# A change to a kernel

A Trainium2 kernel in raw Bass. Each change is traced through the code before it is run; then its result is given, and at the end why.

## The inputs

From the reference program:

~~~python
kernel_name = 'mk_adaln_d2_jaxref_r8_97a993'
~~~

The reference program's inputs, by name, type and shape:

~~~text
L0_attn_seq: float32 [2, 1024, 128]
L0_attn_g_norm: float32 [128]
L0_attn_W_qkv: float32 [128, 3072]
L0_attn_W_out: float32 [1024, 128]
L0_attn_pm: float32 [2, 16, 16, 64]
L0_ffn_gate_w: float32 [64, 128]
L0_ffn_gate_bias: float32 [64]
L0_ffn_Wg: float32 [64, 88, 128]
L0_ffn_Wu: float32 [64, 88, 128]
L0_ffn_Wd: float32 [64, 128, 88]
L0_ffn_Sg: float32 [176, 128]
L0_ffn_Su: float32 [176, 128]
L0_ffn_Sd: float32 [128, 176]
L0_c: float32 [2, 128]
L0_wmod: float32 [128, 768]
L1_attn_norm_w: float32 [128]
L1_attn_op_w: float32 [128, 128]
L1_attn_op_b: float32 [128]
L1_attn_f_in_w: float32 [514, 64]
L1_attn_f_conv_w: float32 [384, 4]
L1_attn_f_conv_b: float32 [384]
L1_attn_f_dt_bias: float32 [2]
L1_attn_f_A_log: float32 [2]
L1_attn_f_D: float32 [2]
L1_attn_f_gnorm_w: float32 [128]
L1_attn_f_outp_w: float32 [64, 128]
L1_attn_b_in_w: float32 [514, 64]
L1_attn_b_conv_w: float32 [384, 4]
L1_attn_b_conv_b: float32 [384]
L1_attn_b_dt_bias: float32 [2]
L1_attn_b_A_log: float32 [2]
L1_attn_b_D: float32 [2]
L1_attn_b_gnorm_w: float32 [128]
L1_attn_b_outp_w: float32 [64, 128]
L1_ffn_w_router: float32 [128, 16]
L1_ffn_b_router: float32 [16]
L1_ffn_w1: float32 [512, 128]
L1_ffn_b1: float32 [512]
L1_ffn_w2: float32 [128, 512]
L1_ffn_b2: float32 [128]
L1_c: float32 [2, 128]
L1_wmod: float32 [128, 768]
~~~

## The kernel

This version passes the check below. Parts that the changes do not touch are left out, as marked.

~~~python
from contextlib import ExitStack
import numpy as np
# ... lines 3 to 8 stand in the diff
AX = mybir.AxisListType
P = 128
BATCH, SEQ = 2, 1024
TOK = BATCH * SEQ
TILES = TOK // P
BLK = 512
BLKS = TOK // BLK
HEADS, DH, SEG, PM = 16, 64, 64, 16
PAIRS = HEADS // 2
KEYS = SEG + PM
ITER = 256
# ... lines 20 to 23 left out
EXPERTS, FF, TOPK, GROUPS, TOPG = 64, 88, 8, 8, 4
GSIZE = EXPERTS // GROUPS
CHUNKS = EXPERTS * FF // P + 2
# ... lines 27 to 33 left out
def alloc(nc, ctx):
    def sb(name, shape, dt=F32):
        return ctx.enter_context(nc.sbuf_tensor(name, shape, dt))
    def ps(name, shape, dt=F32):
        return ctx.enter_context(nc.psum_tensor(name, shape, dt))
    def sem(name):
        return ctx.enter_context(nc.semaphore(name))
    return sb, ps, sem
def stage_modulation(nc, d, g):
    with ExitStack() as ctx:
        sb, ps, sem = alloc(nc, ctx)
# ... lines 45 to 50 left out
        s_c, s_x, s_silu, s_mod, s_dve = sem("m_c"), sem("m_x"), sem("m_silu"), sem("m_mod"), sem("m_dve")
        block = ctx.enter_context(nc.Block())
        @block.sync
        def _(sp):
            sp.dma_start(ct[:, :, :], d["ct"]).then_inc(s_c, 16)
            sp.dma_start(wmod[:, :, :], d["wmod"]).then_inc(s_c, 16)
            sp.dma_start(g.X[:, :], d["xT"]).then_inc(s_x, 16)
            sp.dma_start(g.ident[:, :], d["ident"]).then_inc(s_x, 16)
            sp.dma_start(g.center[:, :], d["center"]).then_inc(s_x, 16)
            sp.dma_start(g.vecs[:, :], d["vecs"]).then_inc(s_x, 16)
            sp.wait_ge(s_x, 64)
        @block.scalar
        def _(act):
            act.wait_ge(s_c, 32)
            nc.scalar.activation(st[:, :, :], ct[:, :, :], ACT.Silu).then_inc(s_silu, 1)
        @block.tensor
        def _(pe):
            pe.wait_ge(s_silu, 1)
            for layer in range(2):
                for v in range(6):
                    mm = nc.tensor.matmul(mp[:, layer, v, :], wmod[:, layer, v * P:(v + 1) * P],
                                          st[:, layer, :], start=True, stop=True)
            mm.then_inc(s_mod, 1)
        @block.vector
        def _(dve):
# ... lines 76 to 83 left out
            nc.vector.tensor_scalar(mag[:, :, :, :], gates, -1.0, None, ALU.mult).then_inc(s_dve, 1)
            nc.vector.tensor_scalar(sgn[:, :, :, :], gates, 0.0, 2.0, ALU.is_ge, ALU.mult).then_inc(s_dve, 1)
# ... lines 86 to 91 left out
            nc.vector.tensor_tensor(gates, mag[:, :, :, :], sgn[:, :, :, :], ALU.mult).then_inc(s_dve, 1)
def stage_norm(nc, g, tag, layer, half, rms=None):
    norms = 2 if rms else 1
    scale, shift = (1, 0) if half == 0 else (4, 3)
    with ExitStack() as ctx:
        sb, ps, sem = alloc(nc, ctx)
        D = sb(tag + "D", [P, TOK])
        SQ = sb(tag + "SQ", [P, norms, TOK])
# ... lines 100 to 107 left out
        s_eps, s_cent, s_dcopy = sem(tag + "eps"), sem(tag + "cent"), sem(tag + "dcopy")
        s_sq, s_ms, s_root, s_inv, s_diag = (sem(tag + n) for n in ("sq", "ms", "root", "inv", "diag"))
        s_r, s_xn, s_h, s_u = (sem(tag + n) for n in ("r", "xn", "h", "u"))
        block = ctx.enter_context(nc.Block())
        TB = BLK // P
        def cols(b):
            return slice(b * BLK, (b + 1) * BLK)
        @block.tensor
        def _(pe):
            def mean_square(n, b):
# ... lines 118 to 120 left out
                for t in range(TB * b, TB * b + TB):
                    mm = nc.tensor.matmul(ms_ps[:, b % 2, t:t + 1], SQ[:, n, t * P:(t + 1) * P], g.mean_col[:, :],
# ... lines 123 to 206 left out
def stage_attention(nc, d, g):
    with ExitStack() as ctx:
        sb, ps, sem = alloc(nc, ctx)
# ... lines 210 to 215 left out
        identb = sb("identb", [P, P], BF16)
# ... lines 217 to 224 left out
        PR = sb("PR", [P, 4, QG, KEYS])
        PT = sb("PT", [KEYS, 2, QG, P])
        OT = sb("OT", [P, 2, PAIRS, ITER])
# ... lines 228 to 232 left out
        s_w, s_pm, s_g = sem("a_w"), sem("a_pm"), sem("a_g")
        s_qk, s_mul, s_add = sem("a_qk"), sem("a_mul"), sem("a_add")
        s_v, s_vev = sem("a_v"), sem("a_vev")
        s_sc, s_mx, s_sub, s_exp, s_sum, s_rc, s_pr = (sem("a_" + n) for n in ("sc", "mx", "sub", "exp", "sum", "rc", "pr"))
        s_tr, s_ptev, s_av, s_oev, s_y, s_yev = (sem("a_" + n) for n in ("tr", "ptev", "av", "oev", "y", "yev"))
# ... lines 238 to 249 left out
        block = ctx.enter_context(nc.Block())
        @block.sync
        def _(sp):
            for dst, src in ((wqk[:, :, :, :], d["wqk"]), (wv[:, :], d["wv"]), (wo[:, :, :], d["wo"]), (cs[:, :], d["cs"]),
                             (pmk[:, :, :], d["pmk"]), (maskb[:, :], d["maskb"]), (identb[:, :], d["identb"])):
                sp.dma_start(dst, src).then_inc(s_w, 16)
            for par in range(2):
                for seg in range(SEGS):
                    sp.dma_start(V[SEG:KEYS, par, seg, :], d["pmv"]).then_inc(s_w, 16)
        LOADS = 16 * (7 + 2 * SEGS)
        @block.tensor
        def _(pe):
            def scores(it, par, u):
                sp_, hh, odd = u // 4, (u // 2) % 2, u % 2
# ... lines 264 to 268 left out
                for j in range(QG):
                    for s in range(2):
                        mm = nc.tensor.matmul(
# ... lines 272 to 276 left out
            def transposes(U, u):
# ... lines 278 to 280 left out
                for j in range(QG):
                    mm = nc.tensor.transpose(pt_bank[0:KEYS, u % 2, j, :], PR[:, u % 4, j, :], g.ident[:, :])
                mm.then_inc(s_tr, 1)
            def values(U, u, it, par):
                sp_, hh, odd = u // 4, (u // 2) % 2, u % 2
# ... lines 286 to 290 left out
                for j in range(QG):
                    head = 2 * (QG * hh + j) + odd
                    for s in range(2):
                        mm = nc.tensor.matmul(o_bank[DH * odd:DH * (odd + 1), j, SEG * s:SEG * (s + 1)],
# ... lines 295 to 297 left out
            def project_qk(n, par, i):
                first = isinstance(n, int) and n == 0 and i < 2
                if not first:
                    pe.wait_ge(s_mul, n * G16 + i - 1)
                for swapped in range(2):
                    mm = nc.tensor.matmul(qk_bank[:, i % 2, swapped * ITER:(swapped + 1) * ITER], wqk[:, i, swapped, :], Gb[:, par, :],
                                          start=True, stop=True)
                mm.then_inc(s_qk, 1)
            def project_v(n, par, v):
                if not (isinstance(n, int) and n == 0 and v == 0):
                    pe.wait_ge(s_vev, n * VH + v)
                seg, half = v // 2, v % 2
                nc.tensor.matmul(v_bank[0:SEG, :], Gb[:, par, SEG * seg:SEG * (seg + 1)], wv[:, 512 * half:512 * (half + 1)],
                                 start=True, stop=True).then_inc(s_v, 1)
            def project_out(it, par, vdone):
                pe.wait_ge(s_oev, (it + 1) * (UNITS // 2))
                pe.wait_ge(s_vev, vdone)
                for hp in range(PAIRS):
                    mm = nc.tensor.matmul(v_bank[:, 0:ITER], wo[:, hp, :], OT[:, par, hp, :],
                                          start=(hp == 0), stop=(hp == PAIRS - 1))
                mm.then_inc(s_y, 1)
            def first():
# ... lines 320 to 326 left out
            def body(it, par, which):
# ... lines 328 to 359 left out
        def _(dve):
# ... lines 361 to 388 left out
            def first():
                load_block(0, 0)
                dve.wait_ge(s_w, LOADS)
# ... lines 392 to 396 left out
            def body(it, par, which):
                if which != "last":
                    load_block(it + 1, 1 - par)
                for u in range(UNITS):
                    softmax_a(it, u)
                    if which != "last":
                        rope(it + 1, 2 * u)
                    softmax_b(it, u)
                    if which != "last":
                        rope(it + 1, 2 * u + 1)
            loops(dve, body, first, noop)
        @block.gpsimd
        def _(pool):
# ... lines 410 to 420 left out
            def normalise(it, u):
                pool.wait_ge(s_rc, it * UNITS + u + 1)
                nc.gpsimd.tensor_tensor(PR[:, u % 4, :, :], PR[:, u % 4, :, :],
                                        RC[:, u % 2, :].unsqueeze(2).broadcast_to([P, QG, KEYS]), ALU.mult).then_inc(s_pr, 1)
            def first():
                for i in range(G16):
                    add(0, 0, i)
            def body(it, par, which):
                for u in range(UNITS):
                    if which != "last":
                        add(it + 1, 1 - par, 2 * u)
                    normalise(it, u)
                    if which != "last":
                        add(it + 1, 1 - par, 2 * u + 1)
            loops(pool, body, first, noop)
        @block.scalar
        def _(act):
# ... lines 438 to 441 left out
            def take_pt(U, u):
                act.wait_ge(s_tr, U + 1)
                if not (isinstance(U, int) and U < 2):
                    act.wait_ge(s_av, U - 1)
                nc.scalar.activation(PT[:, u % 2, :, :], pt_bank[0:KEYS, u % 2, :, :], ACT.Copy).then_inc(s_ptev, 1)
            def take_v(n, par, v):
                act.wait_ge(s_v, n * VH + v + 1)
                if not (isinstance(n, int) and n < 2):
                    act.wait_ge(s_av, (n - 2) * UNITS + (UNITS // 2 if v < VH // 2 else UNITS))
                nc.scalar.activation(V[0:SEG, par, v // 2, 512 * (v % 2):512 * (v % 2 + 1)], v_bank[0:SEG, :],
                                     ACT.Copy).then_inc(s_vev, 1)
            def take_o(U, u, it, par):
                act.wait_ge(s_av, U + 1)
                act.wait_ge(s_y, it + 1)
                sp_, hh = u // 4, (u // 2) % 2
                nc.scalar.activation(OT[:, par, QG * hh:QG * (hh + 1), P * sp_:P * (sp_ + 1)], o_bank[:, :, :],
                                     ACT.Copy).then_inc(s_oev, 1)
            def take_y(it):
                act.wait_ge(s_y, it + 3)
                nc.scalar.activation(g.Y[:, bass.ds(it * ITER, ITER)], v_bank[:, 0:ITER], ACT.Copy).then_inc(s_yev, 1)
            def first():
                for v in range(VH):
                    take_v(0, 0, v)
            def body(it, par, which):
                for u in range(UNITS):
                    old = not (which == "first" and u < 2)
                    pu, pit, ppar = (u - 2, it, par) if u >= 2 else (u + UNITS - 2, it - 1, 1 - par)
                    if old:
                        take_pt(pit * UNITS + pu, pu)
                    exponent(it, u)
                    if u == 2 and which != "first":
                        take_y(it - 1)
                    if which != "last":
                        take_v(it + 1, 1 - par, u)
                    if old and pu % 2:
                        take_o(pit * UNITS + pu, pu, pit, ppar)
            def tail():
                it = ITERS - 1
                for u in (UNITS - 2, UNITS - 1):
                    take_pt(it * UNITS + u, u)
                take_o(it * UNITS + UNITS - 1, UNITS - 1, it, 1)
                take_y(it)
            loops(act, body, first, tail)
def stage_route(nc, d, g):
    with ExitStack() as ctx:
# ... lines 487 to 493 stand in the diff
        GA, GR = sb("GA", [P, TILES, GROUPS + 8 - TOPG]), sb("GR", [P, TILES, GROUPS + 8 - TOPG])
# ... lines 495 to 513 stand in the diff
                    mm.then_inc(s_lg, 1)
# ... lines 515 to 536 stand in the diff
            def step(ins, wait=True):
                nonlocal n
                ins.then_inc(s_v, 1)
                n += 1
                if wait:
                    dve.wait_ge(s_v, n)
            def grouped(t):
                return t[:, :, :].rearrange("p t (a b) -> p (t a) b", b=GSIZE)
            def per_group(t):
                return t[:, :, :].rearrange("p t a -> p (t a)")
            def over_group(t):
# ... lines 548 to 556 stand in the diff
            step(nc.vector.tensor_tensor(grouped(EQ), grouped(SF), over_group(M1), ALU.is_equal))
            step(nc.vector.tensor_reduce(per_group(CNT), grouped(EQ), AX.X, ALU.add))
            step(nc.vector.scalar_tensor_tensor(out=LOW[:, :, :], in0=EQ[:, :, :], scalar=-BIG, in1=SF[:, :, :],
                                                op0=ALU.mult, op1=ALU.add))
            step(nc.vector.tensor_reduce(per_group(M2), grouped(LOW), AX.X, ALU.max))
            step(nc.vector.tensor_scalar(CNT[:, :, :], CNT[:, :, :], 2.0, -BIG, ALU.is_lt, ALU.mult))
            step(nc.vector.tensor_tensor(CNT[:, :, :], CNT[:, :, :], M1[:, :, :], ALU.add))
            step(nc.vector.tensor_tensor(M2[:, :, :], M2[:, :, :], CNT[:, :, :], ALU.max))
            step(nc.vector.tensor_tensor(GA[:, :, 0:GROUPS], M1[:, :, :], M2[:, :, :], ALU.add))
            for t in range(TILES):
                step(nc.vector.max(T8[:, t, :], GA[:, t, :]), wait=(t == TILES - 1))
            for t in range(TILES):
                step(nc.vector.match_replace(GR[:, t, :], T8[:, t, :], GA[:, t, :], -4 * BIG), wait=(t == TILES - 1))
# ... lines 570 to 572 left out
            for t in range(TILES):
                step(nc.vector.max(T8[:, t, :], LOW[:, t, :]), wait=(t == TILES - 1))
            for t in range(TILES):
                step(nc.vector.match_replace(EQ[:, t, :], T8[:, t, :], LOW[:, t, :], -4 * BIG), wait=(t == TILES - 1))
            step(nc.vector.scalar_tensor_tensor(out=SF[:, :, :], in0=EQ[:, :, :], scalar=-4 * BIG, in1=SC[:, :, :],
                                                op0=ALU.is_equal, op1=ALU.mult))
            step(nc.vector.tensor_reduce(WS[:, :], SF[:, :, :], AX.X, ALU.add))
            step(nc.vector.tensor_scalar(WS[:, :], WS[:, :], 1e-20, None, ALU.add))
# ... lines 581 to 611 stand in the diff
                    for k in range(RING):
# ... lines 613 to 707 stand in the diff
DIRS = 2
def stage_mamba_project(nc, d, g, m):
    with ExitStack() as ctx:
        sb, ps, sem = alloc(nc, ctx)
        U2 = sb("U2", [P, DIRS, BATCH, W2])
        wx = sb("wx", [P, DIRS, 3 * P])
        cw = sb("cw", [P, DIRS, 2, 3 * P])
# ... lines 715 to 725 left out
        s_w, s_u2, s_pad, s_wc, s_dt, s_v, s_act, s_job, s_ev, s_sum = (
            sem("p_" + n) for n in ("w", "u2", "pad", "wc", "dt", "v", "act", "job", "ev", "sum"))
# ... lines 728 to 730 left out
        block = ctx.enter_context(nc.Block())
# ... lines 732 to 737 left out
        def _(sp):
            for dst, src in ((wx[:, :, :], d["wxbc"]), (cw[:, :, :, :], d["cw"]), (wz[:, :, :], d["wz"]), (wdt[:, :], d["wdt"]),
                             (cb[:, :, :], d["cb"]), (dtb[:, :], d["dtb"]), (al[:, :], d["alog"]), (m.tri[:, :, :], d["tri"])):
                sp.dma_start(dst, src).then_inc(s_w, 16)
            for b in range(BATCH):
                t0 = b * SEQ
                for dst, src in ((U2[0:HD, 0, b, 3:3 + SEQ], g.U[0:HD, t0:t0 + SEQ]),
                                 (U2[HD:P, 0, b, 4:3 + SEQ], g.U[0:HD, t0:t0 + SEQ - 1]),
                                 (U2[0:HD, 1, b, 0:SEQ], g.U[HD:P, t0:t0 + SEQ]),
                                 (U2[HD:P, 1, b, 0:SEQ - 1], g.U[HD:P, t0 + 1:t0 + SEQ])):
                    sp.dma_start(dst, src).then_inc(s_u2, 16)
        @block.gpsimd
        def _(pool):
            nc.gpsimd.memset(U2[0:HD, 0, :, 0:3], 0.0).then_inc(s_pad, 1)
            nc.gpsimd.memset(U2[HD:P, 0, :, 0:4], 0.0).then_inc(s_pad, 1)
            nc.gpsimd.memset(U2[0:HD, 1, :, SEQ:W2], 0.0).then_inc(s_pad, 1)
            nc.gpsimd.memset(U2[HD:P, 1, :, SEQ - 1:W2], 0.0).then_inc(s_pad, 1)
        @block.tensor
        def _(pe):
            pe.wait_ge(s_w, 128)
            for t in range(TILES):
                mm = nc.tensor.matmul(dt_ps[:, t, :], g.U[:, t * P:(t + 1) * P], wdt[:, :], start=True, stop=True)
            mm.then_inc(s_dt, 1)
# ... lines 761 to 763 left out
            def job(b, h, j, J):
                dr, c = j // 4, j % 4
                pe.wait_ge(s_ev, J + 1)
                base = dr * BATCH * W2 + SHIFT[dr]
                flat = U2[:, :, :, :].rearrange("p a b c -> p (a b c)")
                if c < 3:
                    for q in range(2):
                        mm = nc.tensor.matmul(job_ps[:, j % 4, :], wc[:, dr, q, c * P:(c + 1) * P],
                                              flat[:, bass.ds(b * W2 + h * BLK + (base + q * FAR[dr]), BLK)],
                                              start=(q == 0), stop=(q == 1))
                else:
                    mm = nc.tensor.matmul(job_ps[:, j % 4, :], wz[:, dr, :],
                                          flat[:, bass.ds(b * W2 + h * BLK + base, BLK)], start=True, stop=True)
                mm.then_inc(s_job, 1)
            blocks(pe, job)
            pe.wait_ge(s_v, PROJECT_STEPS)
# ... lines 780 to 786 left out
        def _(act):
            act.sem_inc(s_ev, 4)
            act.wait_ge(s_w, 128)
            nc.scalar.activation(A[:, :], al[:, :], ACT.Exp).then_inc(s_act, 1)
            act.wait_ge(s_v, 3)
            nc.scalar.activation(E[:, :, :], NV[:, :, :], ACT.Exp).then_inc(s_act, 1)
            act.wait_ge(s_v, 4)
            nc.scalar.activation(LN[:, :, :], W1[:, :, :], ACT.Ln).then_inc(s_act, 1)
            nc.scalar.preload_act_table(ACT.Silu)
            def job(b, h, j, J):
# ... lines 797 to 799 left out
                if c < 3:
                    nc.scalar.activation(m.XBC[:, dr, c, at], job_ps[:, j % 4, :], ACT.Silu, bias=cb[:, dr, c:c + 1]).then_inc(s_ev, 1)
                else:
                    nc.scalar.activation(m.SZ[:, dr, at], job_ps[:, j % 4, :], ACT.Silu).then_inc(s_ev, 1)
# ... lines 804 to 807 left out
        def _(dve):
            n = 0
            def step(ins):
                nonlocal n
                ins.then_inc(s_v, 1)
                n += 1
                dve.wait_ge(s_v, n)
            dve.wait_ge(s_w, 128)
            for dr in range(DIRS):
                mm = nc.vector.tensor_tensor(wc[:, dr, :, :], cw[:, dr, :, :],
# ... lines 818 to 839 left out
def stage_mamba_scan(nc, g, m):
    SEQS, STEPS = DIRS * BATCH, SEQ // P
    with ExitStack() as ctx:
        sb, ps, sem = alloc(nc, ctx)
# ... lines 844 to 856 left out
        (s_z, s_cp, s_ar, s_t, s_d, s_ed, s_bt, s_gm, s_dx, s_ds, s_mt, s_y, s_y1, s_y2, s_h1, s_h2, s_yt, s_yev) = (
            sem("s_" + n) for n in ("z", "cp", "ar", "t", "d", "ed", "bt", "gm", "dx", "ds", "mt", "y", "y1", "y2", "h1",
                                    "h2", "yt", "yev"))
        block = ctx.enter_context(nc.Block())
        def early(U, n=2):
            return isinstance(U, int) and U < n
# ... lines 863 to 868 left out
            def step(i):
                for q in range(SEQS):
                    body(i, q, i * SEQS + q)
# ... lines 872 to 882 left out
        def _(act):
            nc.scalar.preload_act_table(ACT.Exp)
            def body(i, q, U):
                dr = q // BATCH
                if not early(U):
                    act.wait_ge(s_y, U - 1)
                nc.scalar.activation(CP[:, q % 2, :, :], m.XBC[:, dr, :, at(i, q)], ACT.Copy).then_inc(s_cp, 1)
                act.wait_ge(s_d, U + 1)
                if not early(U):
                    act.wait_ge(s_mt, U - 1)
                nc.scalar.activation(ED[:, q % 2, :, :], d_ps[:, q % 2, 0:2, :], ACT.Exp).then_inc(s_ed, 1)
                nc.scalar.activation(BT[:, q % 2, :], d_ps[:, q % 2, 2, :], ACT.Copy).then_inc(s_bt, 1)
                if not early(U):
                    take_y(*back(i, q, 2), U - 2)
            def take_y(i, q, U):
                act.wait_ge(s_yt, U + 1)
                nc.scalar.activation(m.YB[:, q // BATCH, at(i, q)], yt_ps[:, q % 2, 0, :], ACT.Copy).then_inc(s_yev, 1)
            def tail():
                for n in (1, 0):
                    i, q = back(*LAST, n)
                    take_y(i, q, i * SEQS + q)
            units(act, body, tail)
        @block.gpsimd
        def _(pool):
            def body(i, q, U):
                dr = q // BATCH
                if not early(U):
                    pool.wait_ge(s_d, U - 1)
                shape = [P, 2, P]
                nc.gpsimd.tensor_tensor(AR[:, q % 2, :, :], m.tri[:, 2 * dr, :].unsqueeze(1).broadcast_to(shape),
                                        m.AA[:, bass.ds(tile(i, q), 1), 2 * dr:2 * dr + 2].rearrange("p o h -> p h o")
                                        .broadcast_to(shape), ALU.mult).then_inc(s_ar, 1)
            units(pool, body, lambda: None)
        @block.tensor
        def _(pe):
# ... lines 918 to 948 left out
            def body(i, q, U):
                phase1(i, q, U)
                if not early(U, 1):
                    phase2(*back(i, q, 1), U - 1)
                if not early(U):
                    turn(*back(i, q, 2), U - 2)
# ... lines 955 to 962 left out
        def _(dve):
            nc.vector.memset(HST[:, :, :, :], 0.0).then_inc(s_z, 1)
            def body(i, q, U):
# ... lines 966 to 996 left out
def stage_mamba_output(nc, d, g, m):
    with ExitStack() as ctx:
        sb, ps, sem = alloc(nc, ctx)
# ... lines 1000 to 1002 left out
        SQ = sb("oSQ", [P, 2, BLK])
# ... lines 1004 to 1009 left out
        s_w, s_e, s_g1, s_g2, s_sq, s_ms, s_st, s_r, s_dg, s_b, s_yn, s_cat, s_cc, s_o, s_out = (
# ... lines 1011 to 1013 left out
        def cols(n):
            return slice((n // 2) * BLK, (n // 2 + 1) * BLK)
        block = ctx.enter_context(nc.Block())
        @block.sync
        def _(sp):
            sp.dma_start(wp[:, :, :], d["wp"]).then_inc(s_w, 16)
            sp.dma_start(op[:, :], d["opT"]).then_inc(s_w, 16)
        @block.tensor
        def _(pe):
            pe.wait_ge(s_w, 32)
            for n in range(ITEMS + 2):
                if n < ITEMS:
# ... lines 1026 to 1028 left out
                    for t in range(4):
                        mm = nc.tensor.matmul(ms_ps[:, n % 2, t:t + 1], SQ[:, n % 2, t * P:(t + 1) * P], g.mean_col[:, :],
# ... lines 1031 to 1103 left out
        sb, _, _ = alloc(nc, ctx)
# ... lines 1105 to 1107 left out
        m.tri = sb("tri", [P, 4, P])
# ... lines 1109 to 1113 left out
def stage_ffn(nc, d, g, out):
    CH = HID1 // P
    with ExitStack() as ctx:
        sb, ps, sem = alloc(nc, ctx)
        wr, br = sb("wr", [P, BLOCKS16]), sb("br", [P, BLOCKS16])
        w1, b1, w2 = sb("w1", [P, HID1]), sb("b1", [P, CH]), sb("w2", [P, CH, P])
        sel, identb = sb("fsel", [BLOCKS16, HID1], BF16), sb("fidentb", [P, P], BF16)
        shape = [P, TILES, BLOCKS16]
        V, MX, SM, RC = sb("fV", shape), sb("fMX", [P, TILES]), sb("fSM", [P, TILES]), sb("fRC", [P, TILES])
        PA, PR = sb("PA", [P, TILES, BLOCKS16 + FTOP]), sb("fPR", [P, TILES, BLOCKS16 + FTOP])
        T8, MK = sb("fT8", [P, TILES, 8]), sb("MK", shape, BF16)
        MKT = sb("MKT", [BLOCKS16, TOK], BF16)
        HR = sb("HR", [P, CH, TOK])
        lg = ps("flg", [P, 512])
        mt_ps = ps("mt_ps", [BLOCKS16, 8, P], BF16)
        h_ps, mb_ps, y_ps = ps("fh", [P, 2, BLK]), ps("fmb", [P, 2, BLK]), ps("fy", [P, 2, BLK])
        s_w, s_lg, s_v, s_exp, s_mt, s_mev, s_h, s_hr, s_mb, s_hm, s_y, s_yb, s_x, s_out = (
            sem("f_" + n) for n in ("w", "lg", "v", "exp", "mt", "mev", "h", "hr", "mb", "hm", "y", "yb", "x", "out"))
        JOBS = BLKS * CH
        def cols(b):
            return slice(b * BLK, (b + 1) * BLK)
        block = ctx.enter_context(nc.Block())
        @block.sync
        def _(sp):
            for dst, src in ((wr[:, :], d["wr"]), (br[:, :], d["br"]), (w1[:, :], d["w1T"]), (b1[:, :], d["b1"]), (w2[:, :, :], d["w2T"]),
                             (sel[:, :], d["self"]), (identb[:, :], d["identb"])):
                sp.dma_start(dst, src).then_inc(s_w, 16)
            for b in range(BLKS):
                sp.wait_ge(s_x, b + 1)
                sp.dma_start(out[:, cols(b)], g.X[:, cols(b)]).then_inc(s_out, 16)
            sp.wait_ge(s_out, 16 * BLKS)
        @block.tensor
        def _(pe):
            pe.wait_ge(s_w, 112)
            for t in range(TILES):
                mm = nc.tensor.matmul(lg[:, t * BLOCKS16:(t + 1) * BLOCKS16], g.H[:, t * P:(t + 1) * P], wr[:, :],
# ... lines 1150 to 1157 left out
            for half in range(2):
                if half:
                    pe.wait_ge(s_mev, 1)
                for t in range(8):
                    mm = nc.tensor.transpose(mt_ps[:, t, :], MK[:, 8 * half + t, :], identb[:, :])
                mm.then_inc(s_mt, 1)
            for J in range(JOBS + 1):
# ... lines 1165 to 1170 left out
                if J >= 1:
# ... lines 1172 to 1176 left out
                    mm = nc.tensor.matmul(y_ps[:, b % 2, :], w2[:, c, :], HR[:, c, cols(b)], start=(c == 0), stop=(c == CH - 1))
# ... lines 1178 to 1180 left out
        def _(act):
            nc.scalar.preload_act_table(ACT.Exp)
            act.wait_ge(s_w, 112)
            for J in range(JOBS):
                if J == 4:
                    act.wait_ge(s_v, 4)
                    nc.scalar.activation(V[:, :, :], V[:, :, :], ACT.Exp).then_inc(s_exp, 1)
                act.wait_ge(s_h, J + 1)
                nc.scalar.activation(HR[:, J % CH, cols(J // CH)], h_ps[:, J % 2, :], ACT.Relu,
                                     bias=b1[:, J % CH:J % CH + 1]).then_inc(s_hr, 1)
            for half in range(2):
                act.wait_ge(s_mt, half + 1)
                nc.scalar.activation(MKT[:, half * SEQ:(half + 1) * SEQ].rearrange("e (t k) -> e t k", t=8),
                                     mt_ps[:, :, :], ACT.Copy).then_inc(s_mev, 1)
            for b in range(BLKS):
                act.wait_ge(s_y, b + 1)
                nc.scalar.activation(g.Y[:, cols(b)], y_ps[:, b % 2, :], ACT.Identity, bias=g.vec["b2"]).then_inc(s_yb, 1)
        @block.vector
        def _(dve):
            n = 0
            def step(ins, wait=True):
                nonlocal n
                ins.then_inc(s_v, 1)
                n += 1
                if wait:
                    dve.wait_ge(s_v, n)
            over = lambda t: t[:, :].unsqueeze(2).broadcast_to(shape)
            dve.wait_ge(s_lg, 1)
# ... lines 1209 to 1219 left out
            for t in range(TILES):
                step(nc.vector.max(T8[:, t, :], PA[:, t, :]), wait=(t == TILES - 1))
            for t in range(TILES):
                step(nc.vector.match_replace(PR[:, t, :], T8[:, t, :], PA[:, t, :], -1.0), wait=(t == TILES - 1))
            step(nc.vector.tensor_scalar(MK[:, :, :], PR[:, :, 0:BLOCKS16], -1.0, None, ALU.is_equal))
            assert n == FFN_STEPS, n
            for J in range(JOBS):
# ... lines 1227 to 1229 left out
                nc.vector.tensor_tensor(at, at, mb_ps[:, J % 2, :], ALU.mult).then_inc(s_hm, 1)
            for b in range(BLKS):
                batch = b * BLK // SEQ
                dve.wait_ge(s_yb, b + 1)
                nc.vector.scalar_tensor_tensor(out=g.X[:, cols(b)], in0=g.Y[:, cols(b)],
                                               scalar=g.mod[:, 1, 5, batch:batch + 1], in1=g.X[:, cols(b)],
                                               op0=ALU.mult, op1=ALU.add).then_inc(s_x, 1)
FFN_STEPS = 43
def stage_residual(nc, g, layer, which):
    with ExitStack() as ctx:
        block = ctx.enter_context(nc.Block())
        @block.vector
        def _(dve):
            for b in range(BATCH):
                cols = slice(b * SEQ, (b + 1) * SEQ)
                nc.vector.scalar_tensor_tensor(out=g.X[:, cols], in0=g.Y[:, cols], scalar=g.mod[:, layer, which, b:b + 1],
                                               in1=g.X[:, cols], op0=ALU.mult, op1=ALU.add)
# ... lines 1247 to 1249 left out
        sb, _, _ = alloc(nc, ctx)
        g = Shared()
        g.X, g.H, g.U, g.Y = (sb(n, [P, TOK]) for n in ("X", "H", "U", "Y"))
        g.mod, g.vecs = sb("mod", [P, 2, 6, BATCH]), sb("vecs", [P, len(VECS)])
        g.ident, g.center, g.ones = (sb(n, [P, P]) for n in ("ident", "center", "ones"))
# ... lines 1255 to 1268 left out
def constants():
    def bits(a):
        return np.ascontiguousarray((np.ascontiguousarray(a, np.float32).view(np.uint32) >> 16).astype(np.uint16))
    inv = (1.0 / np.float32(10000.0) ** (np.arange(0, DH, 2, dtype=np.float32) / np.float32(DH))).astype(np.float32)
    ang = np.repeat(np.arange(SEQ, dtype=np.float32)[:, None] * inv, 2, axis=-1)
    sign = np.where(np.arange(DH) % 2 == 0, np.float32(-1), np.float32(1))
    cs = np.stack([np.cos(ang), np.sin(ang) * sign])
    cs = np.tile(cs.transpose(2, 1, 0), (2, BATCH, 1))
    cs = cs.reshape(P, ITERS, ITER, 2).transpose(0, 1, 3, 2).reshape(P, -1)
    i, j = np.arange(P)[:, None] % SEG, np.arange(KEYS)[None, :]
# ... lines 1279 to 1299 stand in the diff
    L["ct"] = np.stack([a["L0_c"].T, a["L1_c"].T], 1)
    L["wmod"] = np.stack([a["L0_wmod"], a["L1_wmod"]], 1)
    L["vecs"] = np.stack([a["L0_attn_g_norm"], a["L1_attn_norm_w"], a["L1_attn_op_b"], a["L1_ffn_b2"],
                          a["L1_attn_f_gnorm_w"], a["L1_attn_b_gnorm_w"],
                          np.repeat(a["L1_attn_f_D"], HD), np.repeat(a["L1_attn_b_D"], HD)], 1)
    w = a["L0_attn_W_qkv"]
    qk = w[:, 0:2 * HEADS * DH].reshape(P, 2 * PAIRS, P)
    L["wqk"] = np.stack([qk, qk.reshape(P, 2 * PAIRS, P // 2, 2)[..., ::-1].reshape(P, 2 * PAIRS, P)], 2)
    L["wv"] = w[:, 2 * HEADS * DH:]
    L["wo"] = a["L0_attn_W_out"].reshape(PAIRS, P, P).transpose(1, 0, 2)
    pm = a["L0_attn_pm"]
    L["pmk"] = pm[0].reshape(PAIRS, 2, PM, DH).transpose(1, 3, 0, 2).reshape(P, PAIRS, PM)
    L["pmv"] = pm[1].transpose(1, 0, 2).reshape(PM, HEADS * DH)
    L["gateT"] = a["L0_ffn_gate_w"].T
    L["gbias"] = np.broadcast_to(a["L0_ffn_gate_bias"], (P, EXPERTS))
    def hidden(e, s):
        s = np.concatenate([s.reshape(2, FF, P), np.zeros((2, P - FF, P), s.dtype)], 1)
        return np.concatenate([e.reshape(-1, P), s.reshape(-1, P)]).reshape(CHUNKS, P, P)
# ... lines 1318 to 1324 stand in the diff
    L["wz"] = np.stack([np.concatenate([m[:, 0:P], np.zeros((HD, P), m.dtype)]) for m in inw], 1)
    wdt = np.zeros((P, 4), np.float32)
    wdt[0:HD, 0:2], wdt[HD:P, 2:4] = inw[0][:, 4 * P:], inw[1][:, 4 * P:]
    L["wdt"] = wdt
    cw = [a[f"L1_attn_{k}_conv_w"].T for k in dirs]
    L["cw"] = np.stack([np.stack([np.repeat(m[[3 - 2 * q, 2 - 2 * q]], HD, axis=0) for q in range(2)], 1) for m in cw], 1)
    L["cb"] = np.stack([a[f"L1_attn_{k}_conv_b"].reshape(3, P).T for k in dirs], 1)
    L["dtb"] = np.broadcast_to(np.concatenate([a[f"L1_attn_{k}_dt_bias"] for k in dirs]), (P, 4))
    L["alog"] = np.broadcast_to(np.concatenate([a[f"L1_attn_{k}_A_log"] for k in dirs]), (P, 4))
    L["wp"] = np.stack([a[f"L1_attn_{k}_outp_w"].T for k in dirs], 1)
    L["opT"] = a["L1_attn_op_w"].T
    L["wr"] = a["L1_ffn_w_router"]
    L["br"] = np.broadcast_to(a["L1_ffn_b_router"], (P, BLOCKS16))
    L["w1T"] = a["L1_ffn_w1"].T
    L["b1"] = a["L1_ffn_b1"].reshape(HID1 // P, P).T
    L["w2T"] = a["L1_ffn_w2"].T.reshape(HID1 // P, P, P).transpose(1, 0, 2)
    return {k: np.ascontiguousarray(v) for k, v in L.items()}
# ... lines 1342 to 1348 stand in the diff
    d = {n: ap.bitcast(BF16) if arrays[n].dtype == np.uint16 else ap for n, ap in aps.items()}
    out = nc.dram_tensor("out_xT", (P, TOK), F32, kind="ExternalOutput").ap()
    program(nc, d, out)
    r = run_bass_kernel_spmd(nc, [{f"in_{n}": a for n, a in arrays.items()}], core_ids=[0])
    return np.ascontiguousarray(r.results[0]["out_xT"].T).reshape(BATCH, SEQ, P)
~~~

## The check

Each version is built for the chip and then run in the instruction-level simulator with its race detector on. The run must end, and the outputs must be finite and agree with the reference within bounds. A version can fail by a data race, a semaphore race, a deadlock, NaN or inf, wrong values, a read of memory that it has not written, or a refusal by the build. The simulator fills memory that was never written with NaN and refuses most reads of bytes that still belong to an earlier tile.

## Change 1, to the kernel above

~~~diff
--- before.py
+++ after.py
@@ -3,6 +3,7 @@
 import concourse.bass as bass
 from concourse import mybir
 F32 = mybir.dt.float32
+F32R = mybir.dt.float32r
 BF16 = mybir.dt.bfloat16
 ALU = mybir.AluOpType
 ACT = mybir.ActivationFunctionType
@@ -487,7 +488,6 @@
         sb, ps, sem = alloc(nc, ctx)
         gate = sb("gate", [P, EXPERTS])
         gbias = sb("gbias", [P, EXPERTS])
-        identb = sb("ridentb", [P, P], BF16)
         shape = [P, TILES, EXPERTS]
         SC, SF, EQ, LOW = sb("SC", shape), sb("SF", shape), sb("EQ", shape), sb("LOW", shape)
         M1, CNT, M2 = (sb(n, [P, TILES, GROUPS]) for n in ("M1", "CNT", "M2"))
@@ -495,19 +495,19 @@
         T8 = sb("T8", [P, TILES, 8])
         GM = sb("GM", [P, TILES, GROUPS])
         WS, WR = sb("WS", [P, TILES]), sb("WR", [P, TILES])
-        SP = sb("SP", [P, TILES, 2, P], BF16)
+        RH = sb("RH", [P, TILES, EXPERTS], F32R)
+        SP = sb("SP", [P, TILES, 2, EXPERTS])
         lg = ps("lg", [P, 2, TILES // 2, EXPERTS])
-        rt = ps("rt", [P, 2, 2, 4, P], BF16)
-        s_w, s_lg, s_sig, s_v, s_tr, s_ev = (sem("r_" + n) for n in ("w", "lg", "sig", "v", "tr", "ev"))
+        rt = ps("rt", [P, 2, 4, P])
+        s_w, s_lg, s_sig, s_v, s_tr, s_ev, s_hh = (sem("r_" + n) for n in ("w", "lg", "sig", "v", "tr", "ev", "hh"))
         block = ctx.enter_context(nc.Block())
         @block.sync
         def _(sp):
             sp.dma_start(gate[:, :], d["gateT"]).then_inc(s_w, 16)
             sp.dma_start(gbias[:, :], d["gbias"]).then_inc(s_w, 16)
-            sp.dma_start(identb[:, :], d["identb"]).then_inc(s_w, 16)
         @block.tensor
         def _(pe):
-            pe.wait_ge(s_w, 48)
+            pe.wait_ge(s_w, 32)
             for t in range(TILES):
                 mm = nc.tensor.matmul(lg[:, t // 8, t % 8, :], g.H[:, t * P:(t + 1) * P], gate[:, :], start=True, stop=True)
                 if t % 8 == 7:
@@ -515,22 +515,29 @@
             pe.wait_ge(s_v, ROUTE_STEPS)
             for q in range(TILES // 4):
                 if q >= 2:
-                    pe.wait_ge(s_ev, 2 * (q - 1))
-                for part in range(2):
-                    for t in range(4):
-                        mm = nc.tensor.transpose(rt[:, q % 2, part, t, :], SP[:, 4 * q + t, part, :], identb[:, :])
+                    pe.wait_ge(s_ev, q - 1)
+                for t in range(4):
+                    mm = nc.tensor.transpose(rt[:, q % 2, t, :], SP[:, 4 * q + t, :, :], g.ident[:, :])
                 mm.then_inc(s_tr, 1)
+        @block.gpsimd
+        def _(pool):
+            for b in range(BLKS):
+                cols = slice(b * BLK, (b + 1) * BLK)
+                pool.wait_ge(s_hh, b + 1)
+                nc.gpsimd.tensor_tensor(g.Hl[:, cols], g.H[:, cols], g.Hh[:, cols], ALU.subtract)
         @block.scalar
         def _(act):
             nc.scalar.preload_act_table(ACT.Sigmoid)
             for h in range(2):
                 act.wait_ge(s_lg, h + 1)
                 nc.scalar.activation(SC[:, 8 * h:8 * h + 8, :], lg[:, h, :, :], ACT.Sigmoid).then_inc(s_sig, 1)
+            for b in range(BLKS):
+                cols = slice(b * BLK, (b + 1) * BLK)
+                nc.scalar.activation(g.Hh[:, cols], g.H[:, cols], ACT.Copy).then_inc(s_hh, 1)
             for q in range(TILES // 4):
                 act.wait_ge(s_tr, q + 1)
-                for part in range(2):
-                    nc.scalar.activation(g.RT[:, part, q * BLK:(q + 1) * BLK].rearrange("p (t k) -> p t k", t=4),
-                                         rt[:, q % 2, part, :, :], ACT.Copy).then_inc(s_ev, 1)
+                nc.scalar.activation(g.RT[:, q * BLK:(q + 1) * BLK].rearrange("p (t k) -> p t k", t=4),
+                                     rt[:, q % 2, :, :], ACT.Copy).then_inc(s_ev, 1)
         @block.vector
         def _(dve):
             n = 0
@@ -548,9 +555,7 @@
                 return per_group(t).unsqueeze(2).broadcast_to([P, TILES * GROUPS, GSIZE])
             for k in range(8 - TOPG):
                 step(nc.vector.memset(GA[:, :, GROUPS + k:GROUPS + k + 1], BIG * (k + 1)), wait=False)
-            step(nc.vector.memset(SP[:, :, 1, EXPERTS:P], 0.0))
-            step(nc.vector.memset(SP[:, :, 1, EXPERTS:EXPERTS + 1], 1.0))
-            dve.wait_ge(s_w, 48)
+            dve.wait_ge(s_w, 32)
             dve.wait_ge(s_sig, 2)
             step(nc.vector.tensor_tensor(SF[:, :, :], SC[:, :, :], gbias[:, :].unsqueeze(1).broadcast_to(shape), ALU.add))
             step(nc.vector.tensor_reduce(per_group(M1), grouped(SF), AX.X, ALU.max))
@@ -581,31 +586,34 @@
             step(nc.vector.reciprocal(WR[:, :], WS[:, :]))
             step(nc.vector.tensor_scalar(WR[:, :], WR[:, :], 2.5, None, ALU.mult))
             step(nc.vector.tensor_tensor(SF[:, :, :], SF[:, :, :], WR[:, :].unsqueeze(2).broadcast_to(shape), ALU.mult))
-            step(nc.vector.tensor_copy(SP[:, :, 0, 0:EXPERTS], SF[:, :, :]))
-            step(nc.vector.tensor_tensor(SF[:, :, :], SF[:, :, :], SP[:, :, 0, 0:EXPERTS], ALU.subtract))
-            step(nc.vector.tensor_copy(SP[:, :, 0, EXPERTS:P], SF[:, :, :]))
-            step(nc.vector.tensor_tensor(SF[:, :, :], SF[:, :, :], SP[:, :, 0, EXPERTS:P], ALU.subtract))
-            step(nc.vector.tensor_copy(SP[:, :, 1, 0:EXPERTS], SF[:, :, :]))
+            step(nc.vector.tensor_copy(RH[:, :, :], SF[:, :, :]))
+            step(nc.vector.tensor_copy(SP[:, :, 0, :], RH[:, :, :]), wait=False)
+            step(nc.vector.tensor_tensor(SP[:, :, 1, :], SF[:, :, :], RH[:, :, :], ALU.subtract))
             assert n == ROUTE_STEPS, n
-ROUTE_STEPS = 94
+ROUTE_STEPS = 90
 def stage_experts(nc, d, g):
-    RING, TBS = 4, 2
+    RING, TBS, LAG = 4, 2, 2
     LOOPS, REST = CHUNKS // RING, CHUNKS % RING
+    ALL = 2 * CHUNKS
     with ExitStack() as ctx:
         sb, ps, sem = alloc(nc, ctx)
-        W = sb("W", [P, RING, 3, P])
-        SEL = sb("SEL", [P, RING, 2, P], BF16)
-        zero = sb("zero", [P, P], BF16)
-        SG, TT, HH = (sb(n, [P, 2, BLK]) for n in ("SG", "TT", "HH"))
+        W = sb("W", [P, RING, 4, P])
+        WH = sb("WH", [P, RING, 4, P], F32R)
+        WL = sb("WL", [P, RING, 3, P], F32R)
+        zero = sb("zero", [P, BLK], BF16)
+        SG, TT = (sb(n, [P, 2, BLK]) for n in ("SG", "TT"))
+        HH = sb("HH", [P, 4, BLK])
+        HHh, HHl = (sb(n, [P, 4, BLK], F32R) for n in ("HHh", "HHl"))
         g_ps, u_ps, rb_ps, acc = (ps(n, [P, 2, BLK]) for n in ("g_ps", "u_ps", "rb_ps", "acc"))
         s_ld = [sem(f"e_ld{k}") for k in range(RING)]
-        s_z, s_g, s_u, s_rb, s_silu, s_t, s_hh, s_down, s_out = (
-            sem("e_" + n) for n in ("z", "g", "u", "rb", "silu", "t", "hh", "down", "out"))
-        def runs(eng, body, end):
+        s_z, s_wh, s_wl, s_g, s_u, s_rb, s_silu, s_t, s_hh, s_hi, s_lo, s_down, s_out = (
+            sem("e_" + n) for n in ("z", "wh", "wl", "g", "u", "rb", "silu", "t", "hh", "hi", "lo", "down", "out"))
+        def runs(eng, body):
             for half in range(2):
                 n0 = half * CHUNKS
                 def one(i, k):
-                    body(half, i * RING + (n0 + k), (n0 + k) % RING, i + (n0 + k) // RING, isinstance(i, int) and i + k == 0)
+                    body(half, i * RING + (n0 + k), (n0 + k) % RING, i + (n0 + k) // RING,
+                         i * RING + k if isinstance(i, int) else None)
                 for k in range(RING):
                     one(0, k)
                 with eng.Fori(1, LOOPS) as i:
@@ -613,95 +621,134 @@
                         one(i, k)
                 for k in range(REST):
                     one(LOOPS, k)
-                end(half)
         def cols(half, tb):
             return slice((half * TBS + tb) * BLK, (half * TBS + tb + 1) * BLK)
-        def early(U):
-            return isinstance(U, int) and U < 2
+        def early(U, n):
+            return isinstance(U, int) and U < n
+        def shared(c):
+            return c is not None and c >= CHUNKS - 2
         block = ctx.enter_context(nc.Block())
         @block.sync
         def _(sp):
-            def body(half, n, slot, uses, first):
-                if not (isinstance(n, int) and n < RING):
-                    sp.wait_ge(s_down, (n - (RING - 1)) * TBS)
-                chunk = n - half * CHUNKS
-                sp.dma_start(W[:, slot, :, :].rearrange("p a b -> p (a b)"),
-                             d["w3"][bass.ds(chunk, 1), :, :].rearrange("o p n -> (o p) n")).then_inc(s_ld[slot], 16)
-                sp.dma_start(SEL[:, slot, :, :].rearrange("p a b -> p (a b)"),
-                             d["sel"][bass.ds(chunk, 1), :, :].rearrange("o p n -> (o p) n")).then_inc(s_ld[slot], 16)
-            runs(sp, body, lambda half: None)
+            def body(half, n, k, uses, c):
+                if not early(n, RING):
+                    sp.wait_ge(s_wl, n - (RING - 1))
+                sp.dma_start(W[:, k, :, :].rearrange("p a b -> p (a b)"),
+                             d["w4"][bass.ds(n - half * CHUNKS, 1), :, :].rearrange("o p n -> (o p) n")).then_inc(s_ld[k], 16)
+            runs(sp, body)
+        @block.gpsimd
+        def _(pool):
+            def body(half, n, k, uses, c):
+                pool.wait_ge(s_wh, n + 1)
+                nc.gpsimd.tensor_tensor(WL[:, k, :, :], W[:, k, 0:3, :], WH[:, k, 0:3, :], ALU.subtract).then_inc(s_wl, 1)
+            runs(pool, body)
         @block.tensor
         def _(pe):
-            def down(U, slot, tb):
-                pe.wait_ge(s_hh, U + 1)
-                nc.tensor.matmul(acc[:, tb, :], W[:, slot, 2, :], HH[:, tb, :], start=False, stop=False,
-                                 skip_group_check=True).then_inc(s_down, 1)
+            def three(out, k, w, hi, lo, start, stop):
+                nc.tensor.matmul(out, WH[:, k, w, :], hi, start=start, stop=False, skip_group_check=True)
+                nc.tensor.matmul(out, WH[:, k, w, :], lo, start=False, stop=False, skip_group_check=True)
+                return nc.tensor.matmul(out, WL[:, k, w, :], hi, start=False, stop=stop, skip_group_check=True)
+            def down(U, k, tb):
+                j = (2 * k + tb) % 4
+                pe.wait_ge(s_lo, U + 1)
+                three(acc[:, tb, :], k, 2, HHh[:, j, :], HHl[:, j, :], False, False).then_inc(s_down, 1)
             def open_sums(half):
                 if half == 0:
                     pe.wait_ge(s_z, 1)
                 else:
                     pe.wait_ge(s_out, TBS)
                 for tb in range(TBS):
-                    nc.tensor.matmul(acc[:, tb, :], zero[:, :], g.RT[:, 0, 0:BLK], start=True, stop=False,
-                                     skip_group_check=True)
-            def body(half, n, slot, uses, first):
+                    nc.tensor.matmul(acc[:, tb, :], zero[:, 0:P], zero[:, :], start=True, stop=False, skip_group_check=True)
+            def body(half, n, k, uses, c):
                 for tb in range(TBS):
                     U = n * TBS + tb
                     if tb == 0:
-                        pe.wait_ge(s_ld[slot], (uses + 1) * 32)
-                    if not early(U):
+                        pe.wait_ge(s_wh, n + 1)
+                        pe.wait_ge(s_wl, n + 1)
+                    hi, lo = g.Hh[:, cols(half, tb)], g.Hl[:, cols(half, tb)]
+                    if not early(U, 2):
                         pe.wait_ge(s_silu, U - 1)
-                    nc.tensor.matmul(g_ps[:, tb, :], W[:, slot, 0, :], g.H[:, cols(half, tb)], start=True, stop=True).then_inc(s_g, 1)
-                    if not early(U):
+                    three(g_ps[:, tb, :], k, 0, hi, lo, True, True).then_inc(s_g, 1)
+                    if not early(U, 2):
                         pe.wait_ge(s_t, U - 1)
-                    nc.tensor.matmul(u_ps[:, tb, :], W[:, slot, 1, :], g.H[:, cols(half, tb)], start=True, stop=True).then_inc(s_u, 1)
-                    if not early(U):
-                        pe.wait_ge(s_hh, U - 1)
-                    for part in range(2):
-                        mm = nc.tensor.matmul(rb_ps[:, tb, :], SEL[:, slot, part, :], g.RT[:, part, cols(half, tb)],
-                                              start=(part == 0), stop=(part == 1))
-                    mm.then_inc(s_rb, 1)
-                    if first and tb == 0:
+                    three(u_ps[:, tb, :], k, 1, hi, lo, True, True).then_inc(s_u, 1)
+                    if shared(c):
+                        pe.sem_inc(s_rb, 1)
+                    else:
+                        if not early(U, 2):
+                            pe.wait_ge(s_hh, U - 1)
+                        nc.tensor.matmul(rb_ps[:, tb, :], WH[:, k, 3, :], g.RT[:, cols(half, tb)],
+                                         start=True, stop=True).then_inc(s_rb, 1)
+                    if c == 1 and tb == 0:
                         open_sums(half)
-                    else:
-                        down(U - 1, slot if tb else (slot - 1) % RING, 1 - tb)
-            def end(half):
-                down((half + 1) * CHUNKS * TBS - 1, ((half + 1) * CHUNKS - 1) % RING, 1)
-            runs(pe, body, end)
+                    if not early(U, LAG):
+                        down(U - LAG, (k - 1) % RING, tb)
+            runs(pe, body)
+            for tb in range(TBS):
+                down((ALL - 1) * TBS + tb, (ALL - 1) % RING, tb)
         @block.scalar
         def _(act):
             nc.scalar.preload_act_table(ACT.Silu)
-            def body(half, n, slot, uses, first):
-                for tb in range(TBS):
-                    U = n * TBS + tb
-                    act.wait_ge(s_g, U + 1)
-                    if not early(U):
-                        act.wait_ge(s_t, U - 1)
-                    nc.scalar.activation(SG[:, tb, :], g_ps[:, tb, :], ACT.Silu).then_inc(s_silu, 1)
-            def end(half):
+            def round_weights(n, k, uses):
+                act.wait_ge(s_ld[k], (uses + 1) * 16)
+                if not early(n, RING):
+                    act.wait_ge(s_down, (n - (RING - 1)) * TBS)
+                nc.scalar.activation(WH[:, k, :, :], W[:, k, :, :], ACT.Copy).then_inc(s_wh, 1)
+            def high(U, j):
+                act.wait_ge(s_hh, U + 1)
+                if not early(U, 4):
+                    act.wait_ge(s_down, U - 3)
+                nc.scalar.activation(HHh[:, j, :], HH[:, j, :], ACT.Copy).then_inc(s_hi, 1)
+            def take_sums(half):
                 act.wait_ge(s_down, (half + 1) * CHUNKS * TBS)
                 for tb in range(TBS):
                     nc.scalar.activation(g.Y[:, cols(half, tb)], acc[:, tb, :], ACT.Copy).then_inc(s_out, 1)
-            runs(act, body, end)
+            def body(half, n, k, uses, c):
+                for tb in range(TBS):
+                    U, j = n * TBS + tb, (2 * k + tb) % 4
+                    act.wait_ge(s_g, U + 1)
+                    if not early(U, 2):
+                        act.wait_ge(s_t, U - 1)
+                    nc.scalar.activation(SG[:, tb, :], g_ps[:, tb, :], ACT.Silu).then_inc(s_silu, 1)
+                    if not early(U, 1):
+                        high(U - 1, (j - 1) % 4)
+                    if tb == 0 and c == 1 and half == 1:
+                        take_sums(0)
+                if not (isinstance(n, int) and n == ALL - 1):
+                    round_weights(n + 1, (k + 1) % RING, uses + (1 if k == RING - 1 else 0))
+            round_weights(0, 0, 0)
+            runs(act, body)
+            high(ALL * TBS - 1, 3)
+            take_sums(1)
         @block.vector
         def _(dve):
             nc.vector.memset(zero[:, :], 0.0).then_inc(s_z, 1)
-            def body(half, n, slot, uses, first):
+            def low(U, j):
+                dve.wait_ge(s_hi, U + 1)
+                if not early(U, 4):
+                    dve.wait_ge(s_down, U - 3)
+                nc.vector.tensor_tensor(HHl[:, j, :], HH[:, j, :], HHh[:, j, :], ALU.subtract).then_inc(s_lo, 1)
+            def body(half, n, k, uses, c):
                 for tb in range(TBS):
-                    U = n * TBS + tb
+                    U, j = n * TBS + tb, (2 * k + tb) % 4
                     dve.wait_ge(s_silu, U + 1)
                     dve.wait_ge(s_u, U + 1)
                     nc.vector.tensor_tensor(TT[:, tb, :], SG[:, tb, :], u_ps[:, tb, :], ALU.mult).then_inc(s_t, 1)
+                    if not early(U, 1):
+                        low(U - 1, (j - 1) % 4)
                     dve.wait_ge(s_t, U + 1)
-                    dve.wait_ge(s_rb, U + 1)
-                    if not early(U):
-                        dve.wait_ge(s_down, U - 1)
-                    nc.vector.tensor_tensor(HH[:, tb, :], TT[:, tb, :], rb_ps[:, tb, :], ALU.mult).then_inc(s_hh, 1)
-            runs(dve, body, lambda half: None)
+                    if shared(c):
+                        nc.vector.tensor_copy(HH[:, j, :], TT[:, tb, :]).then_inc(s_hh, 1)
+                    else:
+                        dve.wait_ge(s_rb, U + 1)
+                        nc.vector.tensor_tensor(HH[:, j, :], TT[:, tb, :], rb_ps[:, tb, :], ALU.mult).then_inc(s_hh, 1)
+            runs(dve, body)
+            low(ALL * TBS - 1, 3)
 def stage_moe(nc, d, g):
     with ExitStack() as ctx:
         sb, _, _ = alloc(nc, ctx)
-        g.RT = sb("RT", [P, 2, TOK], BF16)
+        g.RT = sb("RT", [P, TOK], F32R)
+        g.Hh, g.Hl = sb("Hh", [P, TOK], F32R), sb("Hl", [P, TOK], F32R)
         stage_route(nc, d, g)
         stage_experts(nc, d, g)
 W2 = SEQ + CONVPAD
@@ -1279,21 +1326,17 @@
     mask = np.where((j >= SEG) | (j <= i), 0.0, -BIG)
     r, c = np.arange(P)[:, None], np.arange(P)[None, :]
     tri = np.stack([r <= c, r > c, r >= c, r < c], axis=1)
-    sel = np.zeros((CHUNKS, P, 2, P), np.float32)
-    for ch in range(CHUNKS):
-        for p in range(P):
-            if ch < CHUNKS - 2:
-                e = (ch * P + p) // FF
-                sel[ch, e, 0, p] = sel[ch, EXPERTS + e, 0, p] = sel[ch, e, 1, p] = 1
-            elif p < FF:
-                sel[ch, EXPERTS, 1, p] = 1
+    sel = np.zeros((CHUNKS, P, P), np.float32)
+    for ch in range(CHUNKS - 2):
+        e = (ch * P + np.arange(P)) // FF
+        sel[ch, e, np.arange(P)] = sel[ch, EXPERTS + e, np.arange(P)] = 1
     self_ = np.repeat(np.eye(BLOCKS16, dtype=np.float32), FBLK, axis=1)
     eye = np.eye(P, dtype=np.float32)
     f = lambda a: np.ascontiguousarray(a, np.float32)
     return {"cs": f(cs), "maskb": bits(np.tile(mask, (1, QG))), "identb": bits(eye), "ident": eye,
-            "center": f(eye - np.float32(1 / P)), "tri": f(tri), "sel": bits(sel.reshape(CHUNKS, P, 2 * P)),
+            "center": f(eye - np.float32(1 / P)), "tri": f(tri), "sel": f(sel),
             "self": bits(self_)}
-def layouts(x):
+def layouts(x, sel):
     a = {k: np.asarray(v) for k, v in x.items()}
     L = {}
     L["xT"] = a["L0_attn_seq"].reshape(TOK, P).T
@@ -1318,7 +1361,7 @@
     wg = hidden(a["L0_ffn_Wg"], a["L0_ffn_Sg"]).transpose(0, 2, 1)
     wu = hidden(a["L0_ffn_Wu"], a["L0_ffn_Su"]).transpose(0, 2, 1)
     wd = hidden(a["L0_ffn_Wd"].transpose(0, 2, 1), a["L0_ffn_Sd"].T)
-    L["w3"] = np.stack([wg, wu, wd], 2).reshape(CHUNKS, P, 3 * P)
+    L["w4"] = np.stack([wg, wu, wd, sel], 2).reshape(CHUNKS, P, 4 * P)
     dirs = ("f", "b")
     inw = [a[f"L1_attn_{k}_in_w"].T for k in dirs]
     L["wxbc"] = np.stack([np.concatenate([m[:, P:4 * P]] * 2, 0) for m in inw], 1)
@@ -1342,7 +1385,8 @@
 def kernel(**inputs):
     import concourse.bacc as bacc
     from concourse.bass_utils import run_bass_kernel_spmd
-    arrays = {**layouts(inputs), **constants()}
+    tables = constants()
+    arrays = {**layouts(inputs, tables.pop("sel")), **tables}
     nc = bacc.Bacc("TRN2", target_bir_lowering=False, num_devices=1)
     aps = {n: nc.dram_tensor(f"in_{n}", a.shape, mybir.dt.from_np(a.dtype), kind="ExternalInput").ap()
            for n, a in arrays.items()}
~~~

### Trace

1. The diff, hunk by hunk.
   - The `F32R` alias is added.
   - Route buffers: `ridentb` goes, `RH` (F32R) appears, `SP` becomes fp32 [P,16,2,64], `rt` becomes fp32 [P,2,4,P], `s_hh` is new and `s_w` waits drop to 32.
   - Route engines: transposes use `g.ident`, gpsimd writes `g.Hl`, ACT writes `g.Hh`, and `s_ev` now counts 1 per q.
   - Route DVE: two memsets go, the five-step split becomes three, and `ROUTE_STEPS` is 90.
   - Experts: `W` gains a fourth plane, and `WH`, `WL`, `HHh`, `HHl` and four-deep `HH` are new. Products have three terms, `LAG` is 2, `runs` loses `end`, and shared chunks skip the router matmul.
   - `stage_moe`: `RT`, `Hh`, `Hl` are F32R.
   - Host: `sel` is [CHUNKS,P,P] and is stacked into `w4`.

2. Route count. The old total was 94. Two memsets go, and five closing steps become three: 94-2-2 = 90, as the assert requires. The four `GA` memsets are issued with `wait=False`. The next `step` waits for `s_v >= 5`, so it covers them. The last wait is for 90, after both `SP` halves. PE waits for the same 90. Loads: two DMAs give 32 in `s_w`. Closed.

3. Route transposes. `lg` is 16*64*4 = 4096 bytes (two banks) and `rt` is 2*4*128*4 = 4096 bytes (two banks). For q=2, PE waits `s_ev >= 1`, and q=0 was evacuated from the same bank. For q=3 it waits for 2. Operands and output are all fp32. `SP[:, 4*q+t, :, :]` is a contiguous 2x64, hence 128 columns. Whether the builder minds the extra dimension is not printed; the geometry is right. Rows 0 to 63 of `RT` carry the high part and rows 64 to 127 the remainder.

4. `Hh` and `Hl`. ACT writes block b and increments `s_hh`; gpsimd waits for b+1 and subtracts, all in SBUF. `g.H` is only read here. The gpsimd results have no semaphore of their own, but the readers sit in the next `nc.Block()`. How a block closes is left out.

5. Space. PSUM in experts: four tensors of two banks, eight in all. SBUF: W 8, WH 8, WL 6, zero 1, SG+TT 8, HH 8, HHh+HHl 16 KiB is 55 KiB, plus 24 for moe and about 34 shared. This is far below 208 KiB.

6. Loop indices. CHUNKS = 46, LOOPS = 11, REST = 2. Half 0 covers n = 0..3, 4..43, 44, 45. In half 1, n=46 has slot 2 and uses 11. Slot 2 was used at 2, 6, ..., 42, eleven times. n=48 has slot 0 and uses 12, after 0..44. One DMA per use makes `(uses+1)*16` right. `shared(c)` is true for c=44 and 45 only. `j = (2*k+tb)%4` equals U%4; the last unit is 183, which gives 3, as the tail states.

7. Who frees `W`? The load for n=4 waits `s_wl >= 1`. That subtraction waited `s_wh >= 1`, so both readers of chunk 0 are done. Only one load per `s_ld[k]` is in flight. `WH` for n=4 waits `s_down >= 2`, meaning downs 0 and 1, the last PE readers of slot 0; each of those came after `s_wl`. `WL` for n=4 follows `s_wh >= 5`. Closed.

8. Activation buffers. `high(4)` waits `s_down >= 1`: down(0) read both `HHh[0]` and `HHl[0]`, and had waited on `s_lo`, so low(0) is done too. HH(4) on DVE comes after low(0), which had waited for high(0). SG(2) waits `s_t >= 1`; gate(2) waits `s_silu >= 1`; up(2) waits `s_t >= 1`; rb(2) waits `s_hh >= 1`. low(U-1) reads `HH` written on its own engine: it waits `s_hi >= U`, which follows `s_hh >= U`. Ordered.

9. Do these waits form a cycle? At unit 8 (n=4), PE needs `s_wh >= 5`. ACT makes it after SG(7) and high(6), needing `s_down >= 2`; down(1) ran in PE unit 3. Then down(6) needs `s_lo >= 7`, made in DVE unit 7 after TT(7), which needs only gate(7) and up(7). high(6) in ACT unit 7 needs HH(6). Every dependency points backwards. At the end, ACT runs high(183), DVE low(183), and PE down(182) and down(183).

10. Half change. At U=92 and 93, PE runs down(90) and down(91), completing 92. At U=94 (c=1) it issues gate, up and rb, then waits `s_out >= 2`. ACT runs SG(94), high(93) with `s_down >= 90`, then `take_sums(0)` with `s_down >= 92`. All of that is available. Then `acc` is cleared before down(92). In half 0 the opening precedes down(0) at U=2, after `s_z`. No hang.

11. `pe.sem_inc(s_rb, 1)` at U=88. Can it meet DVE's `s_rb >= 88` in place of rb(87)? The Trainium skill's PSUM page says a sequencer-only increment may fire while earlier matmuls are in flight. Between rb(87) and this increment, PE waits `s_lo >= 86`, `s_wh`/`s_wl >= 45`, `s_silu >= 87` and `s_t >= 87`. None of them depends on rb(87). So the order is not formally closed. In time, DVE reaches that wait only after `s_u >= 88`, TT(87) and low(86), two 512-wide Vector instructions. rb(87) directly follows up(87), one 512-column matmul of about a quarter microsecond. Values would be right; only a detector that separates sequencer from engine increments would object. It remains a possible fault. Units 88 to 91 have no `s_rb` waiter.

12. Values and operands. F32R meets F32R in each product, and bf16 meets bf16 in the clearing matmul. Every F32R tensor is written by an engine under that dtype. The dropped low-by-low term is tiny. `sel` gives RT[e]+RT[64+e]. Shared rows beyond FF have zero weights, so TT is zero and the plain copy is exact. `w4` stacks four [46,128,128] arrays. `identb` is still in the tables for attention and ffn.

13. Weighing. No certain failure was found. The riskiest new access is `rb_ps` at U=87 behind the mixed `s_rb`, closed in time only by `dve.wait_ge(s_u, U + 1)` and the two Vector instructions after it. `HHh` reuse is closed by `act.wait_ge(s_down, U - 3)`. A pass is more likely, with a semaphore race the first alternative and a builder refusal the second.

Verdict before the run: it passes the check (chance of passing: 62 in 100).

### Result

The version failed with a semaphore race.

~~~text
SemaphoreRace: PE (I-3851) increments semaphore 166:e_rb from 88 to 89 and is not ordered after DVE (I-4890)'s wait for it >= 88, which can be met by PE (I-3834) (incremented it to 88) and also by this update: on hardware the wait may pass after either.
~~~

## Trying a fix

Step 11 found it: I-3851 is `pe.sem_inc(s_rb, 1)`, I-3834 the router matmul that makes 88. A repair must keep one kind of producer on `s_rb`; deleting the increment, with the second half's wait lowered by its four shared units, supplies that.

~~~diff
--- before.py
+++ after.py
@@ -673,7 +673,5 @@
                         pe.wait_ge(s_t, U - 1)
                     three(u_ps[:, tb, :], k, 1, hi, lo, True, True).then_inc(s_u, 1)
-                    if shared(c):
-                        pe.sem_inc(s_rb, 1)
-                    else:
+                    if not shared(c):
                         if not early(U, 2):
                             pe.wait_ge(s_hh, U - 1)
@@ -741,5 +739,5 @@
                         nc.vector.tensor_copy(HH[:, j, :], TT[:, tb, :]).then_inc(s_hh, 1)
                     else:
-                        dve.wait_ge(s_rb, U + 1)
+                        dve.wait_ge(s_rb, U + 1 - 2 * TBS * half)
                         nc.vector.tensor_tensor(HH[:, j, :], TT[:, tb, :], rb_ps[:, tb, :], ALU.mult).then_inc(s_hh, 1)
             runs(dve, body)
~~~

Half 0 ends with `s_rb` at 88, from units 0 to 87. Unit 92 makes 89, and its wait is 92 + 1 - 4 = 89; unit 179 makes 176, also matched. Before unit 92's router matmul PE waits `s_hh >= 91`, which DVE reaches after its wait for 88. Every increment is now a matmul's. The new risk is the offset, which counts correctly. A value error or race beyond unit 88, hidden so far, weighs more. Chance of passing: 84 in 100.

The patched version passed the check.

The run confirms the patch: the check passes through both halves. It was not run on a chip. It cures the fault; the skipped router matmuls stay skipped and no wait is added. The same deletion clears units 179 and 180. The sentence before the patch, "A repair must keep one kind of producer", is too strong: `pe.wait_ge(s_hh, U)` before the increment would also order it. "Its four shared units" are the first half's, 88 to 91.

## Why change 1 failed

The deciding rule is in the Trainium skill's PSUM page: a sequencer-only increment waits only for the dispatch of earlier matmuls, not for their completion. Before the change every `s_rb` increment was attached to a router matmul, and matmuls complete in program order.

On a chip the ordering hole is real: DVE could read `rb_ps` while PE writes it, which that page calls a bank collision. An actual early read looks unlikely; not run.

The trace in hindsight. Step 11 found the exact pair and showed that no wait closes it. It then let timing stand in for order: "Values would be right; only a detector that separates sequencer from engine increments would object". That was assumed, and the printed check lists a semaphore race as a failure whether or not the values come out right. Step 13 called the hole "closed in time" and forecast a pass.

Step 11 also stopped at half 0. The same pattern stands at U=179 and 180: `rb(179)` makes 180, the `sem_inc` follows, and DVE waits for 180. That pair is likely a race as well; the message does not name it, and the patched version removes it too.

Step 9 names only one of two waits. `round_weights` for n=4 does wait `s_down >= 2`, but `high(6)` before it waits `s_down >= 3`, met by down(2) in PE unit 4. The finding of no cycle at that point still holds. Step 13's second alternative, a builder refusal, did not occur; the version reached the race detector.

To carry over. When a change skips a matmul but keeps its semaphore count with a sequencer `sem_inc`, check whether any wait for the last matmul's value can be met by that increment first. The increment is safe when it is ordered after that wait, or after the matmul's own increment. Distance in time between the two closes nothing.
